# A change to a kernel

A Trainium2 kernel in raw Bass. Each change is traced through the code before it is run; then its result is given, and at the end why.

## The inputs

From the reference program:

~~~python
kernel_name = 'mk_conv_preact_d1_conv_nchw256_r4_c3fd2f'
_drawn_inputs = setup_inputs
def setup_inputs(seed: int=0):
    np.random.seed(seed)
    _w = jnp.asarray
    def _rec_inputs():
        import jax
        import jax.numpy as jnp
        _gk = jax.random.key(seed)
        x = -0.0001732 + 1 * jax.random.normal(jax.random.fold_in(_gk, 1), (8, 64, 48, 48), jnp.float32)
        return x
    x = _rec_inputs()
    def _L0_conv_setup():
        import jax, jax.numpy as jnp
        import numpy as np
        B, IN_C, OUT_C, K, S, H, W = (8, 64, 64, 3, 8, 48, 48)
        key = jax.random.key(seed)
        k1, k2, k3, k4, k5 = jax.random.split(key, 5)
        fan_in = IN_C * K * K
        return {'x': jax.random.normal(k1, (B, IN_C, H, W), jnp.float32), 'coupler_w': jax.random.normal(k2, (S, IN_C, 1, 1), jnp.float32) * 0.05, 'coupler_b': jax.random.normal(k3, (S,), jnp.float32) * 0.05, 'weight': jax.random.normal(k4, (OUT_C, IN_C, S, K, K), jnp.float32) * (1.0 / np.sqrt(fan_in)), 'bias': jax.random.normal(k5, (OUT_C,), jnp.float32) * 0.05}
    _L0_conv_all = _L0_conv_setup()
    _L0_conv_in = {k: v for k, v in _L0_conv_all.items() if k in ('coupler_w', 'coupler_b', 'weight', 'bias')}
    del _L0_conv_all
    return {'x': x, 'L0_conv_coupler_w': _L0_conv_in['coupler_w'], 'L0_conv_coupler_b': _L0_conv_in['coupler_b'], 'L0_conv_weight': _L0_conv_in['weight'], 'L0_conv_bias': _L0_conv_in['bias']}
def setup_inputs(seed=0):
    import zlib
    import numpy as np
    out = dict(_drawn_inputs(seed))
    spreads = {}
    factors = {'L0_conv_coupler_b': 3.982}
    for name, (base, spread) in spreads.items():
        noise = np.random.default_rng([zlib.crc32(name.encode()), seed]).standard_normal(out[name].shape)
        drawn = base * np.exp(spread * noise) if base else spread * noise
        out[name] = jnp.asarray(drawn.astype(out[name].dtype))
    for name, factor in factors.items():
        out[name] = (out[name] * factor).astype(out[name].dtype)
    return out
~~~

## The kernel

This version passes the check below. Parts that the changes do not touch are left out, as marked.

~~~python
from contextlib import ExitStack
from concourse import mybir
F32 = mybir.dt.float32
F16 = mybir.dt.float16
I32 = mybir.dt.int32
ALU = mybir.AluOpType
ACT = mybir.ActivationFunctionType
AX = mybir.AxisListType
P = 128
IMAGES, C, H, W = 8, 64, 48, 48
SETS, K = 8, 3
HW = H * W
ROUNDS = IMAGES // 2
PW = W // 2
PAIRS = H * PW
TPI = PAIRS // P
TILES = 2 * TPI
PADDED = (H + 2) * PW
N = SETS * C
POINTS = (1, 2, 0, 3)
NP = len(POINTS)
CHUNK = 384
CHUNKS = HW // CHUNK
LOADS = 3
EPS = 1e-5
X_SCALE = 512.0
W_TOP = 2.0 ** 14
TINY = 2.0 ** -100
FIRST_ROWS = 24
FIRST_PAIRS = FIRST_ROWS * PW
FIRST_TILES = 4
PIX = 2 * TILES
SOON = 6
SOON_PIX = 2 * SOON
LOOK = 2
SETS_OF_BANKS = 3
WARM_SMALL = 14
WARM_MORE = 3
W_STEPS = 8
SCALED_STEPS = 6
PREP_CHAIN = 15
F_PARTS = 4
FIRST_PARTS = 2
BIAS_TILES = 3
BIAS_PARTS = TPI // BIAS_TILES
BIAS_AT = (0, 0, 1, 2, 3, 4)
BIAS_FIRST_AT = (0, 0, 4, 5, 10, 13)
TAIL_PARTS = 2
SUMS_AT = (4, 4)
SQUARES_AT = (5, 6)
EVEN_TILES = 2
SEEDED = 1
NEG_COLS = (K - 1) * PW + SEEDED * P
POINTS_AT = (5, 6, 7, 8)
HEADS_AT = (9, 10, 12, 13)
TAILS_TILE = (8, 9, 11, 12)
EDGES_AT = 11
SCALE_AT = 8
LOAD_AT = 14
def program(nc, x, x_pix, weight, constants, out):
    with ExitStack() as ctx:
        def sb(name, shape, dt=F32):
            return ctx.enter_context(nc.sbuf_tensor(name, shape, dt))
        def sem(name):
            return ctx.enter_context(nc.semaphore(name))
        w_raw = sb("w_raw", [P, K, K, N])
        w_junk = sb("w_junk", [P, K, N])
        w_sum2 = sb("w_sum2", [P, N])
        w_head = sb("w_head", [P, 2, K, N], F16)
        w_tail = sb("w_tail", [P, 2, K, N], F16)
        w_max_part = sb("w_max_part", [P, K + 1])
        w_max = sb("w_max", [P, 2])
        tiny = sb("tiny", [P, 2])
        magnitude = sb("magnitude", [P, 2])
        inverse = sb("inverse", [P, 2])
        scale = sb("scale", [P, 2])
# ... lines 77 to 79 left out
        ones = sb("ones", [P, P])
        ones_exp = sb("ones_exp", [1, 1])
        cw_pts = sb("cw_pts", [P, 2, 3, 2 * SETS], F16)
        consts = sb("consts", [P, 3 * P + 2 * SETS + SETS + C + 1])
        sign_mat = sb("sign_mat", [P, P])
        mean_mat, diff_mat, eye_mat = (consts[:, k * P:(k + 1) * P] for k in range(3))
        cw_pair = consts[:, 3 * P:3 * P + 2 * SETS]
        cb_all = consts[:, 3 * P + 2 * SETS:3 * P + 3 * SETS]
        bias_all = consts[:, 3 * P + 3 * SETS:3 * P + 3 * SETS + C]
        sign = consts[:, 3 * P + 3 * SETS + C:3 * P + 3 * SETS + C + 1]
        minus_half = sb("minus_half", [P, 1])
        x_raw = sb("x_raw", [P, HW])
        stats = sb("stats", [P, CHUNKS, 6])
# ... lines 93 to 126 left out
        half = sb("half", [P, LOOK, 2, SETS // 2, C])
# ... lines 128 to 134 left out
        pair = [ctx.enter_context(nc.psum_tensor(f"pair{s}", [P, 2, N], F32)) for s in range(SETS_OF_BANKS)]
        side = ctx.enter_context(nc.psum_tensor("side", [P, N], F32))
        w_bank = ctx.enter_context(nc.psum_tensor("w_bank", [P, N], F32))
        w_pts = [w_bank[:, :], pair[2][:, 1, :], pair[2][:, 0, :]]
        logit_ps = side[:, 0:PIX * SETS]
        group_ps = side[:, PIX * SETS:PIX * SETS + 3]
        bound_ps = side[:, PIX * SETS + 4:PIX * SETS + 6]
        consts_loaded = sem("consts_loaded")
        w_loaded = [sem(f"w_loaded{r}") for r in range(K)]
        ready = sem("ready")
        w_bounds = sem("w_bounds")
        w_chain = sem("w_chain")
        w_added = sem("w_added")
        w_added_up = sem("w_added_up")
        w_row2 = sem("w_row2")
        w_middle = sem("w_middle")
        sign_made = sem("sign_made")
        w_heads = [sem(f"w_heads{k}") for k in range(2)]
        w_tails = [sem(f"w_tails{k}") for k in range(2)]
        c_heads = sem("c_heads")
        c_tails = sem("c_tails")
        x_loaded = [sem(f"x_loaded{k}") for k in range(LOADS)]
        x_ahead = sem("x_ahead")
        prep = sem("prep")
# ... lines 159 to 164 left out
        bounds_set = sem("bounds_set")
# ... lines 166 to 177 left out
        first_pt = [sem(f"first_pt{k}") for k in range(2)]
        first_late = sem("first_late")
# ... lines 180 to 209 left out
        sel_now_parts, sel_next_parts = ((sel[:, 0:PIX * SETS].rearrange("p (q s) -> p q s", s=SETS),
                                          sel[:, PIX * SETS:PIX * (SETS + 1)]) for sel in (sel_now, sel_next))
        sel_w, sel_sum = sel_now_parts
        def spread(ap, n):
            return ap.unsqueeze(2).to_broadcast([P, ap.shape[1], n])
        def point_operands(k, rows=slice(0, H)):
            even, odd = (x_raw[:, :].rearrange("p (h w a) -> p h w a", w=PW, a=2)[:, rows, :, a] for a in range(2))
            v_rows = v_pts[:, k, :].rearrange("p (h w) -> p h w", w=PW)[:, rows, :]
# ... lines 218 to 221 left out
        def x_part(m, k):
            cols = slice(k * (HW // LOADS), (k + 1) * (HW // LOADS))
            return x_raw[:, cols], x_pair[m, :, cols]
        block = ctx.enter_context(nc.Block())
        @block.sync
        def _(sp):
            def wait(signal, value):
                sp.wait_ge(signal, value)
                sp.nop(nofuse=True)
            def fill_ops(b, g, m):
# ... lines 232 to 238 left out
            def first_fill(k, part):
                at, cols = C * (k % 2), slice(0, PW + FIRST_PAIRS)
                src = (v_head, v_tail)[part]
                sp.dma_start(op[0][at:at + C, part, k // 2, cols], src[0:C, k, cols]) \
                    .then_inc(first_pt[k] if k < 2 else first_late, 16)
            def rest_fill(g):
                cols = slice(PW + FIRST_PAIRS, PADDED)
                for part, (done, src) in enumerate(((h_done, v_head), (t_done, v_tail))):
# ... lines 247 to 251 left out
            def load_res(b, n):
                sp.dma_start(x_res[b].rearrange("p t a c -> p t (a c)"), x_pix_v[n, b, :, :, :]).then_inc(xres_in[b], 16)
            def last_store():
                sp.dma_start(out_v[ROUNDS - 1, 1, :, TPI - 1, :],
# ... lines 256 to 260 left out
            for k in range(LOADS):
                sp.dma_start(*x_part(0, k)).then_inc(x_loaded[k], 16)
            sp.dma_start(consts[:, :], constants).then_inc(consts_loaded, 16)
            for r in range(K):
                sp.dma_start(w_raw[:, r, :, :].rearrange("p b n -> p (b n)"), weight[:, r, :]).then_inc(w_loaded[r], 16)
            for k in range(2):
                wait(h_zero, k + 1)
                first_fill(k, 0)
# ... lines 269 to 280 left out
            def round_(n, more):
                wait(half_done, n * TILES + SETS_OF_BANKS)
                wait(out_done, n * TILES + 1)
                load_res(1, n)
                fill_ops(1, 0, n)
                fill_ops(1, 1, n)
                store(0, n, 0, TPI)
                if more:
                    load_res(0, n + 1)
                    wait(half_done, n * TILES + TPI + SETS_OF_BANKS)
                    fill_ops(0, 0, n + 1)
                    fill_ops(0, 1, n + 1)
                    store(1, n, 0, TPI)
                else:
                    store(1, n, 0, TPI - 2)
                    store(1, n, TPI - 2, TPI - 1)
                    wait(last_steps[1], SETS + 2)
                    last_store()
# ... lines 299 to 304 left out
        def _(pe):
# ... lines 306 to 325 left out
            HALVES = (slice(0, C), slice(C, P))
            TERMS = ((0, w_head), (1, w_head), (0, w_tail))
            def shared(b, j, t, dsts, fresh, term, rows=range(K)):
                part, w = TERMS[term]
                for r in rows:
                    at = t * P + r * PW
                    for lanes, dst in zip(HALVES, dsts):
                        last = nc.tensor.matmul(dst, op[b][lanes, part, j, at:at + P], w[lanes, j, r, :],
                                                start=fresh and term == 0 and r == 0, stop=term == 2 and r == K - 1,
                                                skip_group_check=True)
                        yield last
            def whole(x, t, dst, fresh, term, rows=range(K)):
                part, w = TERMS[term]
                for r in rows:
                    at = t * P + r * PW
                    last = nc.tensor.matmul(dst, x[:, part, at:at + P], w[:, 0, r, :],
                                            start=fresh and term == 0 and r == 0, stop=term == 2 and r == K - 1,
                                            skip_group_check=True)
                return last
            def point_pair(b, j, t, dsts, fresh, begin=False):
                if begin:
                    pe.wait_ge(w_heads[j], 1)
                for term in range(len(TERMS)):
                    if begin and term == 2:
                        pe.wait_ge(w_tails[j], 1)
                    *_, upper, lower = shared(b, j, t, dsts, fresh, term)
                return upper, lower
            def banks(i):
                return pair[i % SETS_OF_BANKS][:, 0, :], pair[i % SETS_OF_BANKS][:, 1, :]
            def first_sums():
                for r in range(K):
                    pe.wait_ge(w_heads[0], r + 1)
                    for i in range(2):
                        for term in range(2):
                            if i < SEEDED:
                                whole(op[0][:, :, 0, :], i, banks(i)[0], True, term, (r,))
                            else:
                                *_, last = shared(0, 0, i, banks(i), True, term, (r,))
                pe.wait_ge(w_tails[0], K)
                for term in range(2):
                    *_, last = shared(0, 0, 2, banks(2), True, term)
                for i in range(SEEDED, 3):
                    *_, upper, lower = shared(0, 0, i, banks(i), True, 2)
                    upper.then_inc(m1_done, SEEDED + 1 if i == SEEDED else 1)
                    lower.then_inc(m2_done, SEEDED + 1 if i == SEEDED else 1)
                for i in range(SEEDED):
                    whole(op[0][:, :, 0, :], i, banks(i)[0], True, 2)
                pe.wait_ge(negated, 1)
                for i in range(SEEDED):
                    for term in range(len(TERMS)):
                        whole(op_neg, i, banks(i)[1], True, term)
            def first_points(i, n, filled=False):
                b, t = i // TPI, i % TPI
                if t == 0 or filled:
                    pe.wait_ge(ops_in[b][0], (n + 1) * 16 * F_PARTS)
                pe.wait_ge(half_done, n * TILES + i + 1)
                upper, lower = point_pair(b, 0, t, banks(i), True)
                upper.then_inc(m1_done, 1)
                lower.then_inc(m2_done, 1)
            def last_points(i, n, begin=False):
                b, t = i // TPI, i % TPI
                if begin and i == 0:
                    pe.wait_ge(first_late, 16 * F_PARTS)
                elif t == 0 or (begin and i == FIRST_TILES):
                    pe.wait_ge(ops_in[b][1], (n + 1) * 16 * F_PARTS)
                if not begin or i >= SEEDED:
                    pe.wait_ge(seeded, n * 2 * TILES + 2 * i + 2 + 2 * LOOK)
                upper, lower = point_pair(b, 1, t, banks(i), False, begin and i == 0)
                upper.then_inc(y_done, 1)
                lower.then_inc(y_done, 1)
            def round_(n, more, begin=False):
                for i in range(TILES):
                    last_points(i, n, begin)
                    if i < TILES - 2 and not (begin and i == 0):
                        first_points(i + 2, n, begin and i + 2 == FIRST_TILES)
                    elif i >= TILES - 2 and more:
                        first_points(i + 2 - TILES, n + 1)
                    if more and i == 5:
                        group_sums(n + 1)
                    if more and i == 12:
                        logits(n + 1)
            def warm_small(count):
                for k in range(count):
                    nc.tensor.matmul(w_bank[:, 2 * P:3 * P], ones[:, :], ones[:, :], start=True, stop=True)
            pe.wait_ge(ready, 1)
            warm_small(WARM_SMALL)
            pe.wait_ge(consts_loaded, 16)
            group_sums(0)
            def kernel_sum(r):
                nc.tensor.matmul(w_pts[r], eye_mat, w_raw[:, r, 0, :], start=True, stop=False)
                nc.tensor.matmul(w_pts[r], eye_mat, w_raw[:, r, 2, :], start=False, stop=False)
                return nc.tensor.matmul(w_pts[r], sign_mat[:, :], w_raw[:, r, 1, :], start=False, stop=True)
            warm_small(WARM_MORE)
            pe.wait_ge(sign_made, 1)
            for r in range(2):
                pe.wait_ge(w_loaded[r], 16)
                kernel_sum(r).then_inc(w_added_up, 1)
            pe.wait_ge(bounds_set, 2)
            pe.wait_ge(w_chain, 2)
            nc.tensor.matmul(bound_ps, ones[:, :], tiny[:, :], start=True, stop=False)
            nc.tensor.matmul(bound_ps, ones[:, :], w_max[:, :], start=False, stop=True).then_inc(w_added, 1)
            pe.wait_ge(w_loaded[2], 16)
            nc.tensor.matmul(w_pts[2], sign_mat[:, :], w_raw[:, 2, 1, :], start=True, stop=False)
            pe.wait_ge(w_row2, 1)
            nc.tensor.matmul(w_pts[2], eye_mat, w_sum2[:, :], start=False, stop=True).then_inc(w_added_up, 1)
            for k in range(2):
                pe.wait_ge(first_pt[k], 16 * FIRST_PARTS)
            first_sums()
            pe.wait_ge(c_tails, 1)
            pe.wait_ge(t_done, 2)
            logits(0)
            round_(0, True, True)
            with pe.Fori(1, ROUNDS - 1) as n:
                round_(n, True)
            round_(ROUNDS - 1, False)
            pe.wait_ge(xb_done, ROUNDS * 2 * BIAS_PARTS)
            for k in range(0, SETS, 2):
                pe.wait_ge(last_steps[0], k + 2)
                last = nc.tensor.matmul(w_bank[:, 0:2 * C], eye_mat, last_prod[:, k:k + 2, :].rearrange("p s c -> p (s c)"),
                                        start=k == 0, stop=k == SETS - 2, skip_group_check=True)
                if k == 0:
                    nc.tensor.matmul(w_bank[:, 0:C], eye_mat, x_res[1][:, TPI - 1, 0, :],
                                     start=False, stop=False, skip_group_check=True)
            last.then_inc(last_sums, 1)
        @block.scalar
        def _(act):
            def edge(m, k):
# ... lines 453 to 455 left out
                act.activation(v_rows[:, :, col:col + 1], x_rows[:, :, col:col + 1, a], ACT.Identity,
                               bias=mean[:, 0:1], scale=-1.0).then_inc(edge_done, 1)
            def scale_and_shift(m):
                act.wait_ge(rstd_done, m + 1)
                act.wait_ge(h_done, m * NP)
                act.wait_ge(t_done, m * NP)
                act.activation(norm_scale[:, :], rstd[:, :], ACT.Copy, scale=X_SCALE).then_inc(norm_steps, 1)
                act.activation(minus_two_mean[:, :], mean, ACT.Copy, scale=-2.0).then_inc(norm_steps, 1)
                act.wait_ge(norm_steps, m * 2)
                act.activation(shift[:, :], minus_two_mean[:, :], ACT.Copy, scale=norm_scale[:, 0:1]).then_inc(scale_ready, 1)
            def edges(m):
                act.wait_ge(scale_ready, m + 1)
# ... lines 468 to 488 left out
            def first_heads(k, part):
                act.wait_ge(scale_ready, 1)
                act.wait_ge(v_first[k], ((1, 2), (2, 3), (2, 3), (2, 3))[k][part])
                if k >= 2:
                    act.wait_ge(edge_done, k - 1)
                lo, hi = ((0, FIRST_PAIRS), (FIRST_PAIRS, PAIRS))[part]
                if part == 1:
                    act.wait_ge(h_done, k)
                act.activation(v_head[:, k, PW + lo:PW + hi], v_pts[:, k, lo:hi], ACT.Copy, scale=norm_scale[:, 0:1]) \
                    .then_inc((h_first, h_done)[part], 1)
            def rest_head(k):
                act.wait_ge(scale_ready, 1)
                act.wait_ge(v_first[k], (2, LOADS)[k])
                act.activation(v_head[:, k, PW + FIRST_PAIRS:PW + PAIRS], v_pts[:, k, FIRST_PAIRS:PAIRS], ACT.Copy,
                               scale=norm_scale[:, 0:1]).then_inc(h_done, 1)
# ... lines 504 to 564 left out
            def copy_m1(i, n):
                act.wait_ge(m1_done, n * TILES + i + 1)
                act.wait_ge(seeded, n * 2 * TILES + 2 * i + 2)
                act.activation(m1_sb[:, i % LOOK, :], pair[i % SETS_OF_BANKS][:, 0, :], ACT.Copy) \
                    .then_inc(m1_copied, SEEDED + 1 if isinstance(n, int) and n == 0 and i == SEEDED else 1)
# ... lines 570 to 604 left out
            def w_heads_of(r):
                act.wait_ge(w_added_up, r + 1)
                act.activation(w_head[:, 0, r, :], w_pts[r], ACT.Copy, scale=half_scale[:, 0:1]).then_inc(w_heads[0], 1)
            def w_heads_of_outer():
                act.activation(w_head[:, 1, :, :], w_raw[:, :, 0, :], ACT.Copy, scale=scale[:, 0:1]).then_inc(w_heads[1], 1)
            def coupler_heads():
                act.activation(cw_pts[:, 0, 1:3, :], cw_pair.unsqueeze(1).to_broadcast([P, 2, 2 * SETS]), ACT.Copy,
                               scale=half_scale[:, 1:2]).then_inc(c_heads, 1)
                act.activation(cw_pts[:, 0, 0, :], cw_pair, ACT.Copy, scale=minus_half_scale[:, 1:2]).then_inc(c_heads, 1)
            def bound_of(r):
                act.wait_ge(w_loaded[r], 16)
                if r:
                    act.wait_ge(w_bounds, r)
                lanes, cols = (slice(0, C), slice(0, K)) if r < 2 else (slice(0, P), slice(0, 1))
                act.activation(w_junk[lanes, cols, :], w_raw[lanes, r, cols, :], ACT.Abs, accum_out=w_max_part[lanes, r:r + 1]) \
                    .then_inc(w_bounds, 1)
            act.wait_ge(ready, 1)
            act.activation(ones_exp[:, :], ones[0:1, 0:1], ACT.Exp)
            act.wait_ge(consts_loaded, 16)
            act.activation(sign_mat[:, :], eye_mat, ACT.Copy, scale=sign).then_inc(sign_made, 1)
            act.wait_ge(prep, 3)
            for k in range(2, NP):
                edge(0, k)
            bound_of(0)
            first_heads(2, 0)
            bound_of(1)
            bound_of(2)
            first_heads(3, 0)
            rest_head(1)
            act.wait_ge(w_chain, SCALED_STEPS)
            for r in range(K):
                w_heads_of(r)
            act.wait_ge(w_chain, W_STEPS)
            coupler_heads()
            rest_head(0)
            w_heads_of_outer()
            for k in range(2):
                act.wait_ge(first_pt[k], 16 * FIRST_PARTS)
            act.activation(op_neg[:, :, :], op[0][:, :, 0, 0:NEG_COLS], ACT.Copy, scale=sign).then_inc(negated, 1)
            load_ahead(1)
            for i in range(SEEDED, 3):
                copy_m1(i, 0)
            first_heads(2, 1)
# ... lines 648 to 654 left out
        def _(dve):
            def statistics(chunks):
                for k in chunks:
                    last = dve.bn_stats(stats[:, k, :], x_raw[:, k * CHUNK:(k + 1) * CHUNK])
                    if k == CHUNKS - 1:
                        last.then_inc(prep, 1)
            def aggregate(m):
                dve.wait_ge(prep, m * PREP_CHAIN + 1)
                dve.nop(nofuse=True)
                dve.bn_aggr(mean_var[:, :], stats[:, :, :]).then_inc(prep, 1)
            def group_variance(m):
                dve.wait_ge(group_done, m + 1)
                dve.wait_ge(edge_done, m * 2)
                dve.tensor_copy(group[:, :], group_ps).then_inc(prep, 1 if isinstance(m, int) and m == 0 else 3)
                dve.wait_ge(prep, m * PREP_CHAIN + 3)
                dve.tensor_tensor(diff_sq[:, :], group_ps[:, 2:3], group[:, 2:3], ALU.mult).then_inc(prep, 1)
                dve.wait_ge(prep, m * PREP_CHAIN + 4)
                dve.scalar_tensor_tensor(var_eps[:, :], group_ps[:, 1:2], EPS, diff_sq[:, :], ALU.add, ALU.add) \
                    .then_inc(prep, 1 if isinstance(m, int) and m == 0 else 2)
# ... lines 674 to 680 left out
            def with_bias(m, part=None):
                signal, base, px = chain(m, part)
                dve.wait_ge(logit_done, m + 1)
                dve.scalar_tensor_tensor(logit[:, px, :], logit_ps.rearrange("p (q s) -> p q s", s=SETS)[:, px, :], undo[:, 1:2],
                                         cb_all.unsqueeze(1).to_broadcast([P, px.stop - px.start, SETS]),
                                         ALU.mult, ALU.add).then_inc(signal, 1)
            def maximum(m, part=None):
                signal, base, px = chain(m, part)
                dve.wait_ge(signal, base + 7)
                dve.tensor_reduce(top[:, px], logit[:, px, :], axis=AX.X, op=ALU.max).then_inc(signal, 1)
            def less_maximum(m, part=None):
                signal, base, px = chain(m, part)
                dve.wait_ge(signal, base + 8)
                dve.tensor_tensor(logit[:, px, :], logit[:, px, :], spread(top[:, px], SETS), ALU.subtract).then_inc(signal, 1)
# ... lines 695 to 722 left out
            def weight_sums(m, dst, part=None):
                signal, base, px = chain(m, part)
                dve.wait_ge(signal, base + 14)
                dve.tensor_tensor(dst[1][:, px], top[:, px], total[:, px], ALU.mult).then_inc(signal, 1)
            def seed(i, n, pixels=(0, 1)):
                plus, minus = (pair[i % SETS_OF_BANKS][:, a, :] for a in range(2))
                m1 = m1_sb[:, i % LOOK, :]
                if 0 in pixels:
                    dve.wait_ge(m2_done, n * TILES + i + 1)
                    dve.wait_ge(m1_copied, n * TILES + i + 1)
                    dve.tensor_tensor(plus, minus, m1, ALU.add).then_inc(seeded, 1)
                if 1 in pixels:
                    dve.tensor_tensor(minus, m1, minus, ALU.subtract).then_inc(seeded, 1)
# ... lines 736 to 754 left out
            def halve(i, n):
                dve.wait_ge(half_used, n * TILES + i + 1)
                dve.wait_ge(low_done, n * TILES + i + 1)
                dve.wait_ge(high_done, n * TILES + i + 1)
                dve.tensor_tensor(half[:, i % LOOK, :, :, :].rearrange("p a s c -> p a (s c)"),
                                  pair[i % SETS_OF_BANKS][:, :, 0:N // 2],
                                  high[:, :, :, :].rearrange("p a s c -> p a (s c)"), ALU.add).then_inc(half_done, 1)
            def last_tile(n):
# ... lines 763 to 778 left out
                dve.wait_ge(last_steps[1], SETS)
                dve.tensor_tensor(y_out[b][:, t, 1, :], last_mixed[:, 0, :], last_mixed[:, 1, :], ALU.add).then_inc(last_steps[1], 1)
                dve.wait_ge(last_sums, 1)
                dve.tensor_reduce(y_out[b][:, t, 0, :], w_bank[:, 0:2 * C].rearrange("p (a c) -> p c a", a=2), axis=AX.X,
                                  op=ALU.add).then_inc(last_steps[1], 1)
            def take_selection(n):
                dve.wait_ge(sel_done, n)
# ... lines 786 to 788 left out
            def round_(n, more, begin=False):
                for i in range(TILES):
# ... lines 791 to 794 left out
                    if begin and i < EVEN_TILES:
                        multiply_odd(i)
                        if i == 0:
                            seed(i + 2, n, (0,))
                            weight_sums(0, sel_now_parts, 0)
                        dve.wait_ge(even_done, i + 1)
                        halve(i, n)
                    elif i + 1 < TILES or more:
                        multiply(i, n)
                        halve(i, n)
                    else:
                        last_tile(n)
                    if begin and i == 1:
                        with_bias(0, 1)
                        maximum(0, 1)
                    if begin and i == 2:
# ... lines 811 to 840 left out
                if more:
                    take_selection(n + 1)
            dve.memset(diff_sq[:, :], 0.0).then_inc(seeded, 2 * (LOOK + SEEDED))
            dve.memset(var_eps[:, :], 0.0).then_inc(half_done, SETS_OF_BANKS)
            def w_tails_of(r):
                dve.wait_ge(w_heads[0], r + 1)
                dve.scalar_tensor_tensor(w_tail[:, 0, r, :], w_pts[r], half_scale[:, 0:1], w_head[:, 0, r, :],
                                         ALU.mult, ALU.subtract).then_inc(w_tails[0], 1)
            def w_tails_of_outer():
                dve.wait_ge(w_heads[1], 1)
                dve.scalar_tensor_tensor(w_tail[:, 1, :, :], w_raw[:, :, 0, :], scale[:, 0:1], w_head[:, 1, :, :],
                                         ALU.mult, ALU.subtract).then_inc(w_tails[1], 1)
            def outer_columns():
                dve.wait_ge(w_loaded[2], 16)
                dve.tensor_tensor(w_sum2[:, :], w_raw[:, 2, 0, :], w_raw[:, 2, 2, :], ALU.add).then_inc(w_row2, 1)
            def middle_bound():
                dve.wait_ge(w_loaded[2], 16)
                dve.tensor_reduce(w_max_part[0:C, K:K + 1], w_raw[0:C, 2, 1, :], axis=AX.X, op=ALU.add,
                                  apply_absolute_value=True).then_inc(w_middle, 1)
            def coupler_tails():
                cw_two = cw_pair.unsqueeze(1).to_broadcast([P, 2, 2 * SETS])
                dve.wait_ge(c_heads, 2)
# ... lines 863 to 866 left out
            def first_input_point(part):
                rows = (slice(0, FIRST_ROWS), slice(FIRST_ROWS, H))[part]
                v_out, even, odd = point_operands(0, rows)
                dve.wait_ge(prep, 6)
                dve.wait_ge(scale_ready, 1)
                dve.scalar_tensor_tensor(v_out, even, twice_mean[:, 0:1], odd, ALU.subtract, ALU.add).then_inc(v_first[0], 1)
            def first_head(k):
                dve.wait_ge(v_first[k], (1, 2)[k])
                dve.tensor_scalar(v_head[:, k, PW:PW + FIRST_PAIRS], v_pts[:, k, 0:FIRST_PAIRS], norm_scale[:, 0:1], None,
                                  ALU.mult).then_inc(h_zero, 1)
            def input_tails_of(k, part, nth=0):
                lo, hi = ((0, FIRST_PAIRS), (FIRST_PAIRS, PAIRS))[part]
                if part == 0:
                    dve.wait_ge(h_zero if k < 2 else h_first, k + 1 if k < 2 else k - 1)
                else:
                    dve.wait_ge(h_done, nth)
                dve.scalar_tensor_tensor(v_tail[:, k, PW + lo:PW + hi], v_pts[:, k, lo:hi], norm_scale[:, 0:1],
                                         v_head[:, k, PW + lo:PW + hi], ALU.mult, ALU.subtract) \
                    .then_inc((t_first, t_done)[part], 1)
            def weight_bound():
                dve.wait_ge(w_bounds, K)
                dve.wait_ge(w_middle, 1)
                dve.tensor_reduce(w_max[:, 0:1], w_max_part[:, :], axis=AX.X, op=ALU.max).then_inc(w_chain, 1)
            def scales():
                dve.wait_ge(w_added, 1)
                dve.tensor_scalar(magnitude[:, :].bitcast(I32), bound_ps.bitcast(I32), 0x7F800000, None,
                                  ALU.bitwise_and).then_inc(w_chain, 1)
                dve.wait_ge(w_chain, 3)
                dve.reciprocal(inverse[:, :], magnitude[:, :]).then_inc(w_chain, 1)
                dve.wait_ge(w_chain, 4)
                for dst, by in ((half_scale, W_TOP / 2), (scale, W_TOP), (minus_half_scale, -W_TOP / 2)):
                    dve.tensor_scalar(dst[:, :], inverse[:, :], by, None, ALU.mult).then_inc(w_chain, 1)
                dve.tensor_scalar(undo[:, :], magnitude[:, :], 1.0 / (W_TOP * X_SCALE), None, ALU.mult).then_inc(w_chain, 1)
            dve.memset(tiny[:, :], TINY).then_inc(bounds_set, 1)
            dve.memset(w_max_part[C:P, :], 0.0).then_inc(bounds_set, 1)
            for j in range(LOADS):
                dve.wait_ge(x_loaded[j], 16)
                statistics(range(j * CHUNKS // LOADS, (j + 1) * CHUNKS // LOADS))
            aggregate(0)
            dve.wait_ge(consts_loaded, 16)
            dve.tensor_reduce(w_max[:, 1:2], cw_pair, axis=AX.X, op=ALU.max,
                              apply_absolute_value=True).then_inc(w_chain, 1)
            group_variance(0)
            dve.tensor_scalar(twice_mean[:, :], group_ps[:, 0:1], 2.0, None, ALU.mult).then_inc(prep, 1)
            first_scale()
            first_input_point(0)
            for k in range(2):
                first_head(k)
            for k in range(2):
                input_tails_of(k, 0)
            middle_bound()
            weight_bound()
            outer_columns()
            scales()
            first_input_point(1)
            input_tails_of(2, 0)
            for r in range(K):
                w_tails_of(r)
# ... lines 925 to 928 left out
            w_tails_of_outer()
            for i in range(SEEDED, 2):
                seed(i, 0)
            with_bias(0, 0)
            maximum(0, 0)
            less_maximum(0, 0)
            add_up(0, 0)
# ... lines 936 to 945 left out
        def _(pool):
            def inverse_deviation(m):
                pool.wait_ge(prep, m * PREP_CHAIN + 5)
                pool.tensor_tensor(rstd[:, :], var_eps[:, :], minus_half[:, :], ALU.pow).then_inc(rstd_done, 1)
            def input_tails(m, k):
                pool.wait_ge(h_done, m * NP + k + 1)
                if k < 2:
                    pool.wait_ge(first_pt[0], 16 * FIRST_PARTS)
                    pool.wait_ge(first_pt[1], 16 * FIRST_PARTS)
                else:
                    pool.wait_ge(first_late, 16 * F_PARTS)
                for b in range(2):
                    pool.wait_ge(ops_in[b][k // 2], m * 16 * F_PARTS)
# ... lines 959 to 1004 left out
            def round_(n, more, begin=False):
                input_and_bias(0, 0, n)
                for i in range(TILES):
                    if i + 1 < TILES or more:
                        finish(i, n)
                    if more and i == 6:
                        inverse_deviation(n + 1)
                    for part in range(1, 2 * BIAS_PARTS):
                        if i == (BIAS_FIRST_AT if begin else BIAS_AT)[part]:
                            input_and_bias(part // BIAS_PARTS, part % BIAS_PARTS, n)
                    if more and i in POINTS_AT:
                        input_point(n + 1, POINTS_AT.index(i))
                    if more and i in TAILS_TILE:
                        input_tails(n + 1, TAILS_TILE.index(i))
# ... lines 1019 to 1029 left out
            for j in range(LOADS - 1):
                pool.wait_ge(x_loaded[j], 16)
                for k in range(1, NP):
                    raw_point(k, j)
            inverse_deviation(0)
            pool.wait_ge(x_loaded[LOADS - 1], 16)
            raw_point(1, LOADS - 1)
            pool.wait_ge(t_first, 3)
# ... lines 1038 to 1048 left out
            pool.wait_ge(sel_copied, 1)
            for k in range(2, NP):
                late_tails(k)
            pool.wait_ge(consts_loaded, 16)
            round_(0, True, True)
            with pool.Fori(1, ROUNDS - 1) as n:
                round_(n, True)
            round_(ROUNDS - 1, False)
def kernel(x, L0_conv_coupler_w, L0_conv_coupler_b, L0_conv_weight, L0_conv_bias):
# ... lines 1058 to 1060 left out
    x = np.asarray(x)
    x_pix = x.transpose(0, 2, 3, 1).reshape(IMAGES, TPI, P, 2 * C)
    taps = np.asarray(L0_conv_weight).transpose(1, 3, 4, 2, 0).reshape(C, K, K, N)
    weight = np.concatenate([taps, taps[:, :, ::-1]], axis=0).reshape(P, K, K * N)
    same_group = np.kron(np.eye(P // 2, dtype=np.float32), np.ones((2, 2), np.float32))
    eye = np.eye(P, dtype=np.float32)
    matrices = np.stack([0.5 * same_group, eye - 0.5 * same_group, eye], axis=1)
    coupler = np.zeros((P, 2 * SETS), np.float32)
    for b in range(2):
        coupler[C * b:C * b + C, SETS * b:SETS * b + SETS] = np.asarray(L0_conv_coupler_w).reshape(SETS, C).T
    constants = np.concatenate([matrices.reshape(P, 3 * P), coupler,
                                np.broadcast_to(np.asarray(L0_conv_coupler_b), (P, SETS)),
                                np.broadcast_to(np.asarray(L0_conv_bias), (P, C)),
                                np.repeat(np.float32([[1.0], [-1.0]]), C, axis=0)], axis=1)
    host = {
        "x": x,
        "x_pix": x_pix,
        "weight": weight,
        "constants": constants,
    }
    host = {name: np.ascontiguousarray(a) for name, a in host.items()}
    nc = bacc.Bacc("TRN2", target_bir_lowering=False, num_devices=1)
    args = {name: nc.dram_tensor(name, a.shape, F32, kind="ExternalInput").ap() for name, a in host.items()}
    out = nc.dram_tensor("out", x_pix.shape, F32, kind="ExternalOutput").ap()
    program(nc, out=out, **args)
# ... lines 1086 to 1088 left out
~~~

## The check

Each version is built for the chip and then run in the instruction-level simulator with its race detector on. The run must end, and the outputs must be finite and agree with the reference within bounds. A version can fail by a data race, a semaphore race, a deadlock, NaN or inf, wrong values, a read of memory that it has not written, or a refusal by the build. The simulator fills memory that was never written with NaN and refuses most reads of bytes that still belong to an earlier tile.

## Change 1, to the kernel above

~~~diff
--- before.py
+++ after.py
@@ -34,8 +34,9 @@
 SOON_PIX = 2 * SOON
 LOOK = 2
 SETS_OF_BANKS = 3
-WARM_SMALL = 14
-WARM_MORE = 3
+WARM_SMALL = 10
+WARM_BETWEEN = 3
+WARM_MORE = 4
 W_STEPS = 8
 SCALED_STEPS = 6
 PREP_CHAIN = 15
@@ -57,18 +58,17 @@
 EDGES_AT = 11
 SCALE_AT = 8
 LOAD_AT = 14
-def program(nc, x, x_pix, weight, constants, out):
+def program(nc, x, x_pix, weight, constants, late_constants, out):
     with ExitStack() as ctx:
         def sb(name, shape, dt=F32):
             return ctx.enter_context(nc.sbuf_tensor(name, shape, dt))
         def sem(name):
             return ctx.enter_context(nc.semaphore(name))
-        w_raw = sb("w_raw", [P, K, K, N])
-        w_junk = sb("w_junk", [P, K, N])
-        w_sum2 = sb("w_sum2", [P, N])
+        w_raw = sb("w_raw", [P, K, N + N // 2])
+        w_junk = sb("w_junk", [P, N + N // 2])
         w_head = sb("w_head", [P, 2, K, N], F16)
         w_tail = sb("w_tail", [P, 2, K, N], F16)
-        w_max_part = sb("w_max_part", [P, K + 1])
+        w_max_part = sb("w_max_part", [P, K])
         w_max = sb("w_max", [P, 2])
         tiny = sb("tiny", [P, 2])
         magnitude = sb("magnitude", [P, 2])
@@ -80,13 +80,16 @@
         ones = sb("ones", [P, P])
         ones_exp = sb("ones_exp", [1, 1])
         cw_pts = sb("cw_pts", [P, 2, 3, 2 * SETS], F16)
-        consts = sb("consts", [P, 3 * P + 2 * SETS + SETS + C + 1])
-        sign_mat = sb("sign_mat", [P, P])
-        mean_mat, diff_mat, eye_mat = (consts[:, k * P:(k + 1) * P] for k in range(3))
-        cw_pair = consts[:, 3 * P:3 * P + 2 * SETS]
-        cb_all = consts[:, 3 * P + 2 * SETS:3 * P + 3 * SETS]
-        bias_all = consts[:, 3 * P + 3 * SETS:3 * P + 3 * SETS + C]
-        sign = consts[:, 3 * P + 3 * SETS + C:3 * P + 3 * SETS + C + 1]
+        consts = sb("consts", [P, 4 * P + 2 * SETS + 2])
+        mean_mat, diff_mat, twin_mat, turn_mat = (consts[:, k * P:(k + 1) * P] for k in range(4))
+        cw_pair = consts[:, 4 * P:4 * P + 2 * SETS]
+        lanes_of = [consts[:, 4 * P + 2 * SETS + k:4 * P + 2 * SETS + k + 1] for k in range(2)]
+        late_consts = sb("late_consts", [P, P + SETS + C + 1])
+        eye_mat = late_consts[:, 0:P]
+        cb_all = late_consts[:, P:P + SETS]
+        bias_all = late_consts[:, P + SETS:P + SETS + C]
+        sign = late_consts[:, P + SETS + C:P + SETS + C + 1]
+        turn_half = [sb(f"turn_half{k}", [P, P]) for k in range(2)]
         minus_half = sb("minus_half", [P, 1])
         x_raw = sb("x_raw", [P, HW])
         stats = sb("stats", [P, CHUNKS, 6])
@@ -140,15 +143,14 @@
         group_ps = side[:, PIX * SETS:PIX * SETS + 3]
         bound_ps = side[:, PIX * SETS + 4:PIX * SETS + 6]
         consts_loaded = sem("consts_loaded")
+        late_loaded = sem("late_loaded")
         w_loaded = [sem(f"w_loaded{r}") for r in range(K)]
         ready = sem("ready")
         w_bounds = sem("w_bounds")
         w_chain = sem("w_chain")
         w_added = sem("w_added")
         w_added_up = sem("w_added_up")
-        w_row2 = sem("w_row2")
-        w_middle = sem("w_middle")
-        sign_made = sem("sign_made")
+        turns_made = sem("turns_made")
         w_heads = [sem(f"w_heads{k}") for k in range(2)]
         w_tails = [sem(f"w_tails{k}") for k in range(2)]
         c_heads = sem("c_heads")
@@ -240,7 +242,7 @@
                 at, cols = C * (k % 2), slice(0, PW + FIRST_PAIRS)
                 src = (v_head, v_tail)[part]
                 sp.dma_start(op[0][at:at + C, part, k // 2, cols], src[0:C, k, cols]) \
-                    .then_inc(first_pt[k] if k < 2 else first_late, 16)
+                    .then_inc(first_pt[part] if k < 2 else first_late, 16)
             def rest_fill(g):
                 cols = slice(PW + FIRST_PAIRS, PADDED)
                 for part, (done, src) in enumerate(((h_done, v_head), (t_done, v_tail))):
@@ -262,7 +264,8 @@
                 sp.dma_start(*x_part(0, k)).then_inc(x_loaded[k], 16)
             sp.dma_start(consts[:, :], constants).then_inc(consts_loaded, 16)
             for r in range(K):
-                sp.dma_start(w_raw[:, r, :, :].rearrange("p b n -> p (b n)"), weight[:, r, :]).then_inc(w_loaded[r], 16)
+                sp.dma_start(w_raw[:, r, :], weight[:, r, :]).then_inc(w_loaded[r], 16)
+            sp.dma_start(late_consts[:, :], late_constants).then_inc(late_loaded, 16)
             for k in range(2):
                 wait(h_zero, k + 1)
                 first_fill(k, 0)
@@ -353,17 +356,22 @@
             def banks(i):
                 return pair[i % SETS_OF_BANKS][:, 0, :], pair[i % SETS_OF_BANKS][:, 1, :]
             def first_sums():
+                def piece(i, term, rows):
+                    if i < SEEDED:
+                        whole(op[0][:, :, 0, :], i, banks(i)[0], True, term, rows)
+                    else:
+                        *_, last = shared(0, 0, i, banks(i), True, term, rows)
+                pe.wait_ge(first_pt[0], 16 * FIRST_PARTS)
                 for r in range(K):
                     pe.wait_ge(w_heads[0], r + 1)
                     for i in range(2):
-                        for term in range(2):
-                            if i < SEEDED:
-                                whole(op[0][:, :, 0, :], i, banks(i)[0], True, term, (r,))
-                            else:
-                                *_, last = shared(0, 0, i, banks(i), True, term, (r,))
+                        piece(i, 0, (r,))
+                pe.wait_ge(first_pt[1], 16 * FIRST_PARTS)
+                for i in range(2):
+                    piece(i, 1, range(K))
                 pe.wait_ge(w_tails[0], K)
                 for term in range(2):
-                    *_, last = shared(0, 0, 2, banks(2), True, term)
+                    piece(2, term, range(K))
                 for i in range(SEEDED, 3):
                     *_, upper, lower = shared(0, 0, i, banks(i), True, 2)
                     upper.then_inc(m1_done, SEEDED + 1 if i == SEEDED else 1)
@@ -409,27 +417,30 @@
                     nc.tensor.matmul(w_bank[:, 2 * P:3 * P], ones[:, :], ones[:, :], start=True, stop=True)
             pe.wait_ge(ready, 1)
             warm_small(WARM_SMALL)
+            for k in range(1, LOADS):
+                pe.wait_ge(x_loaded[k], 16)
+                warm_small(WARM_BETWEEN)
+            pe.wait_ge(prep, 1)
+            warm_small(1)
             pe.wait_ge(consts_loaded, 16)
             group_sums(0)
             def kernel_sum(r):
-                nc.tensor.matmul(w_pts[r], eye_mat, w_raw[:, r, 0, :], start=True, stop=False)
-                nc.tensor.matmul(w_pts[r], eye_mat, w_raw[:, r, 2, :], start=False, stop=False)
-                return nc.tensor.matmul(w_pts[r], sign_mat[:, :], w_raw[:, r, 1, :], start=False, stop=True)
+                nc.tensor.matmul(w_pts[r], twin_mat, w_raw[:, r, 0:N], start=True, stop=True)
+                for k in range(2):
+                    cols = slice(k * (N // 2), (k + 1) * (N // 2))
+                    last = nc.tensor.matmul(w_pts[r][:, cols], turn_half[k][:, :], w_raw[:, r, N:N + N // 2],
+                                            start=False, stop=True, skip_group_check=True)
+                return last
             warm_small(WARM_MORE)
-            pe.wait_ge(sign_made, 1)
-            for r in range(2):
+            pe.wait_ge(turns_made, 2)
+            for r in range(K):
+                if r == 2:
+                    pe.wait_ge(bounds_set, 1)
+                    pe.wait_ge(w_chain, 2)
+                    nc.tensor.matmul(bound_ps, ones[:, :], tiny[:, :], start=True, stop=False)
+                    nc.tensor.matmul(bound_ps, ones[:, :], w_max[:, :], start=False, stop=True).then_inc(w_added, 1)
                 pe.wait_ge(w_loaded[r], 16)
                 kernel_sum(r).then_inc(w_added_up, 1)
-            pe.wait_ge(bounds_set, 2)
-            pe.wait_ge(w_chain, 2)
-            nc.tensor.matmul(bound_ps, ones[:, :], tiny[:, :], start=True, stop=False)
-            nc.tensor.matmul(bound_ps, ones[:, :], w_max[:, :], start=False, stop=True).then_inc(w_added, 1)
-            pe.wait_ge(w_loaded[2], 16)
-            nc.tensor.matmul(w_pts[2], sign_mat[:, :], w_raw[:, 2, 1, :], start=True, stop=False)
-            pe.wait_ge(w_row2, 1)
-            nc.tensor.matmul(w_pts[2], eye_mat, w_sum2[:, :], start=False, stop=True).then_inc(w_added_up, 1)
-            for k in range(2):
-                pe.wait_ge(first_pt[k], 16 * FIRST_PARTS)
             first_sums()
             pe.wait_ge(c_tails, 1)
             pe.wait_ge(t_done, 2)
@@ -439,6 +450,7 @@
                 round_(n, True)
             round_(ROUNDS - 1, False)
             pe.wait_ge(xb_done, ROUNDS * 2 * BIAS_PARTS)
+            pe.wait_ge(late_loaded, 16)
             for k in range(0, SETS, 2):
                 pe.wait_ge(last_steps[0], k + 2)
                 last = nc.tensor.matmul(w_bank[:, 0:2 * C], eye_mat, last_prod[:, k:k + 2, :].rearrange("p s c -> p (s c)"),
@@ -606,7 +618,7 @@
                 act.wait_ge(w_added_up, r + 1)
                 act.activation(w_head[:, 0, r, :], w_pts[r], ACT.Copy, scale=half_scale[:, 0:1]).then_inc(w_heads[0], 1)
             def w_heads_of_outer():
-                act.activation(w_head[:, 1, :, :], w_raw[:, :, 0, :], ACT.Copy, scale=scale[:, 0:1]).then_inc(w_heads[1], 1)
+                act.activation(w_head[:, 1, :, :], w_raw[:, :, 0:N], ACT.Copy, scale=scale[:, 0:1]).then_inc(w_heads[1], 1)
             def coupler_heads():
                 act.activation(cw_pts[:, 0, 1:3, :], cw_pair.unsqueeze(1).to_broadcast([P, 2, 2 * SETS]), ACT.Copy,
                                scale=half_scale[:, 1:2]).then_inc(c_heads, 1)
@@ -615,32 +627,31 @@
                 act.wait_ge(w_loaded[r], 16)
                 if r:
                     act.wait_ge(w_bounds, r)
-                lanes, cols = (slice(0, C), slice(0, K)) if r < 2 else (slice(0, P), slice(0, 1))
-                act.activation(w_junk[lanes, cols, :], w_raw[lanes, r, cols, :], ACT.Abs, accum_out=w_max_part[lanes, r:r + 1]) \
-                    .then_inc(w_bounds, 1)
+                act.activation(w_junk[:, :], w_raw[:, r, :], ACT.Abs, accum_out=w_max_part[:, r:r + 1]).then_inc(w_bounds, 1)
             act.wait_ge(ready, 1)
             act.activation(ones_exp[:, :], ones[0:1, 0:1], ACT.Exp)
             act.wait_ge(consts_loaded, 16)
-            act.activation(sign_mat[:, :], eye_mat, ACT.Copy, scale=sign).then_inc(sign_made, 1)
+            for k in range(2):
+                act.activation(turn_half[k][:, :], turn_mat, ACT.Copy, scale=lanes_of[k]).then_inc(turns_made, 1)
+            for r in range(K):
+                bound_of(r)
             act.wait_ge(prep, 3)
             for k in range(2, NP):
                 edge(0, k)
-            bound_of(0)
             first_heads(2, 0)
-            bound_of(1)
-            bound_of(2)
-            first_heads(3, 0)
-            rest_head(1)
             act.wait_ge(w_chain, SCALED_STEPS)
             for r in range(K):
                 w_heads_of(r)
             act.wait_ge(w_chain, W_STEPS)
             coupler_heads()
+            first_heads(3, 0)
+            rest_head(1)
             rest_head(0)
-            w_heads_of_outer()
             for k in range(2):
                 act.wait_ge(first_pt[k], 16 * FIRST_PARTS)
+            act.wait_ge(late_loaded, 16)
             act.activation(op_neg[:, :, :], op[0][:, :, 0, 0:NEG_COLS], ACT.Copy, scale=sign).then_inc(negated, 1)
+            w_heads_of_outer()
             load_ahead(1)
             for i in range(SEEDED, 3):
                 copy_m1(i, 0)
@@ -796,7 +807,6 @@
                         multiply_odd(i)
                         if i == 0:
                             seed(i + 2, n, (0,))
-                            weight_sums(0, sel_now_parts, 0)
                         dve.wait_ge(even_done, i + 1)
                         halve(i, n)
                     elif i + 1 < TILES or more:
@@ -804,6 +814,8 @@
                         halve(i, n)
                     else:
                         last_tile(n)
+                    if begin and i == 0:
+                        weight_sums(0, sel_now_parts, 0)
                     if begin and i == 1:
                         with_bias(0, 1)
                         maximum(0, 1)
@@ -848,15 +860,8 @@
                                          ALU.mult, ALU.subtract).then_inc(w_tails[0], 1)
             def w_tails_of_outer():
                 dve.wait_ge(w_heads[1], 1)
-                dve.scalar_tensor_tensor(w_tail[:, 1, :, :], w_raw[:, :, 0, :], scale[:, 0:1], w_head[:, 1, :, :],
+                dve.scalar_tensor_tensor(w_tail[:, 1, :, :], w_raw[:, :, 0:N], scale[:, 0:1], w_head[:, 1, :, :],
                                          ALU.mult, ALU.subtract).then_inc(w_tails[1], 1)
-            def outer_columns():
-                dve.wait_ge(w_loaded[2], 16)
-                dve.tensor_tensor(w_sum2[:, :], w_raw[:, 2, 0, :], w_raw[:, 2, 2, :], ALU.add).then_inc(w_row2, 1)
-            def middle_bound():
-                dve.wait_ge(w_loaded[2], 16)
-                dve.tensor_reduce(w_max_part[0:C, K:K + 1], w_raw[0:C, 2, 1, :], axis=AX.X, op=ALU.add,
-                                  apply_absolute_value=True).then_inc(w_middle, 1)
             def coupler_tails():
                 cw_two = cw_pair.unsqueeze(1).to_broadcast([P, 2, 2 * SETS])
                 dve.wait_ge(c_heads, 2)
@@ -885,7 +890,6 @@
                     .then_inc((t_first, t_done)[part], 1)
             def weight_bound():
                 dve.wait_ge(w_bounds, K)
-                dve.wait_ge(w_middle, 1)
                 dve.tensor_reduce(w_max[:, 0:1], w_max_part[:, :], axis=AX.X, op=ALU.max).then_inc(w_chain, 1)
             def scales():
                 dve.wait_ge(w_added, 1)
@@ -898,7 +902,6 @@
                     dve.tensor_scalar(dst[:, :], inverse[:, :], by, None, ALU.mult).then_inc(w_chain, 1)
                 dve.tensor_scalar(undo[:, :], magnitude[:, :], 1.0 / (W_TOP * X_SCALE), None, ALU.mult).then_inc(w_chain, 1)
             dve.memset(tiny[:, :], TINY).then_inc(bounds_set, 1)
-            dve.memset(w_max_part[C:P, :], 0.0).then_inc(bounds_set, 1)
             for j in range(LOADS):
                 dve.wait_ge(x_loaded[j], 16)
                 statistics(range(j * CHUNKS // LOADS, (j + 1) * CHUNKS // LOADS))
@@ -912,12 +915,10 @@
             first_input_point(0)
             for k in range(2):
                 first_head(k)
-            for k in range(2):
-                input_tails_of(k, 0)
-            middle_bound()
             weight_bound()
-            outer_columns()
+            input_tails_of(0, 0)
             scales()
+            input_tails_of(1, 0)
             first_input_point(1)
             input_tails_of(2, 0)
             for r in range(K):
@@ -929,6 +930,7 @@
             w_tails_of_outer()
             for i in range(SEEDED, 2):
                 seed(i, 0)
+            dve.wait_ge(late_loaded, 16)
             with_bias(0, 0)
             maximum(0, 0)
             less_maximum(0, 0)
@@ -1049,7 +1051,7 @@
             pool.wait_ge(sel_copied, 1)
             for k in range(2, NP):
                 late_tails(k)
-            pool.wait_ge(consts_loaded, 16)
+            pool.wait_ge(late_loaded, 16)
             round_(0, True, True)
             with pool.Fori(1, ROUNDS - 1) as n:
                 round_(n, True)
@@ -1061,22 +1063,26 @@
     x = np.asarray(x)
     x_pix = x.transpose(0, 2, 3, 1).reshape(IMAGES, TPI, P, 2 * C)
     taps = np.asarray(L0_conv_weight).transpose(1, 3, 4, 2, 0).reshape(C, K, K, N)
-    weight = np.concatenate([taps, taps[:, :, ::-1]], axis=0).reshape(P, K, K * N)
+    half = N // 2
+    weight = np.concatenate([np.concatenate([taps[:, :, 0, :], taps[:, :, 1, 0:half]], axis=2),
+                             np.concatenate([taps[:, :, 2, :], taps[:, :, 1, half:N]], axis=2)], axis=0)
     same_group = np.kron(np.eye(P // 2, dtype=np.float32), np.ones((2, 2), np.float32))
     eye = np.eye(P, dtype=np.float32)
-    matrices = np.stack([0.5 * same_group, eye - 0.5 * same_group, eye], axis=1)
+    twin = np.tile(np.eye(C, dtype=np.float32), (2, 2))
+    side = np.repeat(np.float32([[1.0], [-1.0]]), C, axis=0)
+    matrices = np.stack([0.5 * same_group, eye - 0.5 * same_group, twin, twin * side.T], axis=1)
     coupler = np.zeros((P, 2 * SETS), np.float32)
     for b in range(2):
         coupler[C * b:C * b + C, SETS * b:SETS * b + SETS] = np.asarray(L0_conv_coupler_w).reshape(SETS, C).T
-    constants = np.concatenate([matrices.reshape(P, 3 * P), coupler,
-                                np.broadcast_to(np.asarray(L0_conv_coupler_b), (P, SETS)),
-                                np.broadcast_to(np.asarray(L0_conv_bias), (P, C)),
-                                np.repeat(np.float32([[1.0], [-1.0]]), C, axis=0)], axis=1)
+    constants = np.concatenate([matrices.reshape(P, 4 * P), coupler, side > 0, side < 0], axis=1).astype(np.float32)
+    late_constants = np.concatenate([eye, np.broadcast_to(np.asarray(L0_conv_coupler_b), (P, SETS)),
+                                     np.broadcast_to(np.asarray(L0_conv_bias), (P, C)), side], axis=1)
     host = {
         "x": x,
         "x_pix": x_pix,
         "weight": weight,
         "constants": constants,
+        "late_constants": late_constants,
     }
     host = {name: np.ascontiguousarray(a) for name, a in host.items()}
     nc = bacc.Bacc("TRN2", target_bir_lowering=False, num_devices=1)
~~~

### Trace

1. Hunks in diff order.
- Constants: WARM_SMALL 10, WARM_BETWEEN 3, WARM_MORE 4.
- `w_raw` becomes [128,3,768], `w_junk` [128,768], `w_max_part` [128,3]; `w_sum2` goes.
- `consts` becomes 4*128+16+2 = 530 columns. `late_consts` (201) and two `turn_half` appear; `sign_mat` goes.
- Semaphores: `late_loaded` and `turns_made` in; `w_row2`, `w_middle` and `sign_made` out.
- `first_pt` is indexed by part.
- SP: weight DMA slices change, and a late load is added.
- PE: `first_sums`, warm-up waits and `kernel_sum` change; a tail wait is added.
- ACT: turn matrices are made, and bounds, heads and `op_neg` are reordered.
- DVE: `weight_sums` moves, three helpers or memsets go, tails are reordered, and a `late_loaded` wait is added.
- Pool: its wait changes. Host: weight and constants are relaid.

2. Host shapes. `taps` is (64,3,3,512). Each half-concatenation on axis 2 gives (64,3,512+256), and on axis 0 (128,3,768), matching `w_raw`. The matrices stack to (128,4,128), so constants are 512+16+1+1 = 530. Late constants are 128+8+64+1 = 201. `side > 0` is boolean, but the concatenation with floats and `.astype(np.float32)` settle the type. `late_constants` reaches `program` through `**args`.

3. Does `kernel_sum` give the same values? The old result was g0+g2+g1 on lanes 0–63 and g0+g2−g1 on 64–127. Now lanes c and 64+c hold g0 and g2 in columns 0:512; `twin` has ones at k≡m mod 64, so output m is g0+g2. `turn_mat` carries the sign of column m. `scale=lanes_of[0]` keeps rows 0–63, which hold g1 columns 0:256; `lanes_of[1]` keeps rows 64–127, which hold g1 columns 256:512. Outputs go to `cols` 0:256 and 256:512. The values agree.

4. Accumulation bits. The first matmul has `start=True` over all 512 columns and 128 lanes, so every bit of that bank is set and the two `start=False` matmuls add. They follow a `stop=True`; the Trainium skill's PSUM page says last_mm has no observable effect, and `skip_group_check=True` is given. Nothing on PE touches the bank in between. Output is 512 fp32, one bank.

5. `turn_half` and bounds. PE waits `turns_made` 2; ACT waits `consts_loaded` first. `bound_of(r)` waits `w_loaded[r]`, then writes all 128 lanes of column r. The removed memset covered only lanes 64–127, columns left unwritten there by the old code; now three columns by 128 lanes are all written before `weight_bound` waits `w_bounds` K. Old lanes 0–63 had no memset, so `accum_out` overwrites. `bounds_set` now reaches 1, and PE waits 1.

6. Is the bound still valid? `w_max` is summed over 128 lanes by `ones`. For any output, |g0|+|g1|+|g2| is spread over lanes c and 64+c, each covered by its lane's sum for some row, so the total still bounds it. Magnitude stays of the old order, so fp16 heads do not overflow.

7. Removed waits. `outer_columns` and `middle_bound` carried DVE's `w_loaded[2]` waits. `w_tails_of_outer` reads `w_raw[:, :, 0:N]` after `w_heads[1]`, incremented by ACT after it waited all three `w_loaded`. That orders the read. Column 0 on the lower lanes and column 2 on the upper are the old outer contents.

8. Bounds moved ahead of the edges: can the `bound_ps` matmul now meet an ACT read of the `side` bank? The edges use `mean`, whose definition is left out. `group_variance` waits `edge_done` before it overwrites `group`, and the edges wait `prep` 3, the copy into `group`; this points to `mean` lying in SBUF `group`. DVE's printed reads of `group_ps` precede `weight_bound` on its FIFO, and PE waits `w_chain` 2. No printed line gives a bank conflict.

9. `first_pt[part]`: k=0 and k=1 each add 16, so each semaphore ends at 32, and every printed wait is 32. After `first_pt[0]`, both lane halves of part 0 are in `op[0]` group 0; `piece(i, 0, (r,))` reads part 0 only. Term 1 reads part 1 after `first_pt[1]`. Term 2 reads part 0 with `w_tail` after `w_tails[0]` 3. `start` comes at term 0, r 0, still the first into each bank. `piece(2, …)` writes `pair[2]`, which holds `w_pts[1]` and `w_pts[2]`, only after `w_tails[0]` 3, which follows all head and tail reads.

10. Cycle at startup? ACT: turns, bounds (DMA only), edges (prep 3), `first_heads(2,0)`, then `w_chain` 6. DVE: `weight_bound` needs ACT bounds; `input_tails_of(0,0)` needs `h_zero` 1 from itself; `scales` needs `w_added`. PE gives it after `w_chain` 2, turns and two weight rows. Then `w_chain` goes 3 to 8 without ACT. `input_tails_of(2,0)` needs `h_first` 1, done by then. `first_heads(3,0)` moves after `coupler_heads`, whose 8 comes from DVE alone. ACT's `first_pt` wait needs tails 0 and 1, both ahead of `w_tails_of` on DVE. `h_done` keeps its order rest 1, rest 0. SP lines 269–280 are left out; neither `h_first` nor `h_done` newly depends on them. No cycle shows.

11. PE's added `x_loaded[1]`, `x_loaded[2]` and `prep` 1 waits are met by initial loads and the statistics. `warm_small` writes `w_bank` before `kernel_sum(0)` on the same queue.

12. Late constants: `sign` for `op_neg` waits; `cb_all` waits before `with_bias(0, 0)`; Pool waits before its first round; PE waits before the tail use of `eye_mat`. The old `kernel_sum` use of `eye_mat` is gone. The load itself waits on nothing.

13. `weight_sums(0, …, 0)` now follows `even_done` 1 and `halve(0)`. Could either need it? `even_products` is left out. `halve` reads its products from PSUM `pair`, which Pool cannot touch per the Trainium skill's PSUM page, so Pool's bias work, the likely user of `sel_sum`, is not their producer. `halve(0)` needs `half_used` 1, a credit that cannot come from `finish(0)` consuming this same result. The sum still precedes `with_bias(0, 1)`. The remaining waits lie in left-out code and show no cycle.

14. Space: `w_raw` sheds 9216 bytes per partition and `w_junk` 3072, far above the additions.

15. Nothing found fails. The riskiest new access is PE's early part-0 read of `op[0]`, closed by `pe.wait_ge(first_pt[0], 16 * FIRST_PARTS)`; the moved `weight_sums` is the remaining doubt. The forecast is a pass.

Verdict before the run: it passes the check (chance of passing: 83 in 100).

### Result

The version passed the check. It also gave the right result on a Trainium2 chip.

## Why change 1 passed

A near version failed with a semaphore race:

~~~text
SemaphoreRace: PE (I-275) waits for semaphore $144 first_pt0 >= 16, which can be met by SP (I-62) (incremented it to 16) and also by SP (I-68) (incremented it to 32): on hardware the wait may pass after either.
~~~

From that version to this one:

~~~diff
--- before.py
+++ after.py
@@ -243,5 +243,5 @@
                 src = (v_head, v_tail)[part]
                 sp.dma_start(op[0][at:at + C, part, k // 2, cols], src[0:C, k, cols]) \
-                    .then_inc(first_pt[k] if k < 2 else first_late, 16)
+                    .then_inc(first_pt[part] if k < 2 else first_late, 16)
             def rest_fill(g):
                 cols = slice(PW + FIRST_PAIRS, PADDED)
@@ -362,12 +362,10 @@
                     else:
                         *_, last = shared(0, 0, i, banks(i), True, term, rows)
-                for k in range(2):
-                    pe.wait_ge(first_pt[k], 16)
+                pe.wait_ge(first_pt[0], 16 * FIRST_PARTS)
                 for r in range(K):
                     pe.wait_ge(w_heads[0], r + 1)
                     for i in range(2):
                         piece(i, 0, (r,))
-                for k in range(2):
-                    pe.wait_ge(first_pt[k], 16 * FIRST_PARTS)
+                pe.wait_ge(first_pt[1], 16 * FIRST_PARTS)
                 for i in range(2):
                     piece(i, 1, range(K))
~~~

The riskiest place is the PE's early read of `op[0]`: heads (part 0) can be multiplied before the tails (part 1) have arrived.

In the near version `first_pt[k]` counted both parts of one point. Its wait `pe.wait_ge(first_pt[k], 16)` meant "the head fill has landed". The message says first_pt0 >= 16 can be met by SP (I-62), which raised it to 16, or by SP (I-68), which raised it to 32. These are likely the head and tail fills of point 0.

The deciding rule is the Trainium skill's DMA page: a DMA's 16 increments come from engines that finish independently. Two in-flight DMAs on one semaphore can therefore fill an intermediate count before the first has landed. A partial count then names no transfer, unless the later DMA is ordered after the wait or after the increments that the wait counts.

Here `.then_inc(first_pt[part] if k < 2 else first_late, 16)` groups fills by part. Two DMAs add 16 each, and every printed wait asks for `16 * FIRST_PARTS` = 32, the full total. Reaching it requires both lane halves of that part, in any order. `piece(i, 0, (r,))` reads part 0 after `first_pt[0]`; `piece(i, 1, range(K))` reads part 1 after `first_pt[1]`. ACT and Pool wait for 32 on both semaphores.

The trace in hindsight. The forecast was right. Step 9 decided it: two additions of 16 per semaphore, every printed wait at 32, and part 1 read only after `first_pt[1]`. Step 15 named the same access and its closing line. Two clauses are inexact, and neither touches the result. Step 5 says the removed memset covered columns the old code left unwritten on lanes 64–127, but the old `bound_of(2)` wrote column 2 on all 128 lanes. Step 13 says `halve` reads its products from PSUM `pair`, but `halve` also adds `high`, whose producer is left out. Step 9 did not say why a wait of 16 would be unsafe; the near version's message supplies that. Step 8's placing of `mean` in `group`, step 10's remark on the unprinted SP lines and step 13's account of `even_done` and `half_used` rested on left-out code or inference. The passing runs met no failure at those places, but do not confirm the inferences.

To carry over. When a consumer is moved ahead to start after only some of several DMAs, check that its wait counts exactly the increments of those DMAs, and that any other transfer on the same semaphore is ordered after the wait or after those increments.
